# A change to a kernel

A Trainium2 kernel in raw Bass. Each change is traced through the code before it is run; then its result is given, and at the end why.

## The inputs

The reference program's inputs, by name, type and shape:

~~~text
x: float32 [8, 100, 256]
ctx_1024: float32 [8, 361, 256]
L0_xattn_Wq: float32 [256, 256]
L0_xattn_bq: float32 [256]
L0_xattn_Wk: float32 [256, 256]
L0_xattn_bk: float32 [256]
L0_xattn_Wv: float32 [256, 256]
L0_xattn_bv: float32 [256]
L0_xattn_Wp: float32 [256, 256]
L0_xattn_bp: float32 [256]
L0_ffn_ln_gamma: float32 [256]
L0_ffn_ln_beta: float32 [256]
L0_ffn_router_w: float32 [8, 256]
L0_ffn_gate_up_w: float32 [8, 1536, 256]
L0_ffn_down_w: float32 [8, 256, 768]
L0_ffn_shared_gate_up_w: float32 [512, 256]
L0_ffn_shared_down_w: float32 [256, 256]
L1_xattn_W: float32 [256, 256]
L1_xattn_b: float32 [256]
L1_ffn_router_w: float32 [8, 256]
L1_ffn_w1: float32 [8, 256, 1024]
L1_ffn_b1: float32 [8, 1024]
L1_ffn_w2: float32 [8, 1024, 256]
L1_ffn_b2: float32 [8, 256]
~~~

## The kernel

This version passes the check below. Parts that the changes do not touch are left out, as marked.

~~~python
import math
from collections import namedtuple
from contextlib import ExitStack
import numpy as np
import concourse.bass as bass
from concourse import mybir
NB, TOK, C = 8, 100, 256
KEYS = 361
HEADS = 16
HD = C // HEADS
KC = 2
P = 128
NE = 8
KCH = 3
KR = -(-KEYS // KCH)
KLAST = KEYS - (KCH - 1) * KR
FF0 = 768
FFS = 256
GU = 2 * FF0
FC0 = FF0 // P
EW = KC * GU + FC0 * C
TOPK = 2
TILES = (TOPK * NB * TOK + NE * (P - 1)) // P
SLOTS = TILES * P
FF1 = 1024
FC1 = FF1 // P
CAP = math.ceil(1.5 * NB * TOK / NE)
HALF = CAP // 2
ROWS1 = NE * CAP + NB * TOK
HG = HEADS // KC
KV = P + HG
NT = NB * TOK
HT = NT // 2
SHARED_ORDER = (1, 0)
EPS = 1e-5
MOMENTS = 3
BANK = 512
CONST = [("ident", P), ("headmask", KC * KV), ("earlier", P), ("ones", P), ("expert_m", NB * NE),
         ("tile_edge", NE * (TILES // 2)), ("tile_no", TILES), ("cap_base", NB * NE), ("spare_row", NB), ("minus_half", 1),
         ("zero", C)]
CONST_AT = {}
_at = 0
# ... lines 43 to 45 left out
CONST_W = _at
def constants():
    c = {n: np.zeros((P, w), np.float32) for n, w in CONST}
    c["ident"][:] = np.eye(P)
    part_head = np.arange(P) // HD
# ... lines 51 to 56 left out
    c["expert_m"][:] = np.tile(np.arange(NE) - NE, NB)
    c["tile_edge"][:] = np.tile(P * np.arange(TILES // 2), NE)
    c["tile_no"][:] = np.arange(TILES)
    c["cap_base"][:] = np.tile(CAP * np.arange(NE), NB)
    c["spare_row"][:] = NE * CAP + TOK * np.arange(NB)[None, :] + t[:, None]
    c["minus_half"][:] = -0.5
    return np.concatenate([c[n] for n, _ in CONST], axis=1)
def after(eng, sem, n):
    if isinstance(n, int) and n <= 0:
        return
    eng.wait_ge(sem, n)
def after_alone(eng, sem, n):
    after(eng, sem, n)
    if not isinstance(n, int):
        eng.nop(nofuse=True)
Beat = namedtuple("Beat", "n half pair")
def beat(j, k):
    return Beat(2 * j + k, k % 2, j + k // 2)
SEMS = """
x0_in x_in consts_in wk_in attn_w_in ctx_even ctx_odd small_in experts_in zeroed
moments0 rstd0 xn_ready xn_transposed xnT_ready
kq_done kq_biased kq_max kq_centered kq_exp v_done v_copied kq_sum kq_recip q_ready vr_ready
kv_done kvm_ready q_transposed qT_ready attn_done den_recip attn_scaled q_plus_bv o_ready o_transposed oT_ready
proj_done x_plus_bp x1_ready
moments1 rstd1 n1_ready moments2 rstd2 n2_ready scaled_by_gamma nrm_ready nrm_kept nrm_transposed nrmT_ready
zero_pad
logitsT_done logitsT_copied logits_done centred exponentials routing_step gap gap_exp both_hot rank_done rank_copied
tile_off slots_ready scattered
sh_up_done sh_silu sh_hid sh_down_done x1s_ready
xg_even xg_odd xg_transposed xgT_ready gu_done silu_done h_ready h_transposed hT_lo hT_hi down_done y_copied y_even y_odd
yg_even yg_odd wx_in ctx2_even ctx2_odd
comb1 x2_ready moments3 rstd3 xn3_ready xn3_transposed xn3T_ready
kT_done kT_ready vT_done vn_ready q1_done q1T_ready score_done score_max neg_max p_ready p_recip p_transposed pT_ready
av_done x3_ready moments4 rstd4 xn4_made xn4_ready xn4_transposed xn4T_ready
r_logitsT_done r_logitsT_copied r_logits_done r_centred r_exponentials r_hots r_rank_done
r_pick r_slots_ready r_scattered
w1_even w1_odd w2_even w2_odd xe_even xe_odd xe_transposed xeT_ready up1_done gelu_done down1_done yT_ready yT_transposed
y1_copied y1_even y1_odd z_even z_odd out_ready out_stored
""".split()
Sems = namedtuple("Sems", SEMS)
def two_layers(nc, x_d, ctx_d, proj_w_d, bias_d, rows_d, routers_d, shared_w_d, experts_d, wx_d, bx_d,
               w1_d, b1_d, w2_d, b2_d, consts_d, out_d):
    f32, u32, i32 = mybir.dt.float32, mybir.dt.uint32, mybir.dt.int32
    ACT, ALU, AX = mybir.ActivationFunctionType, mybir.AluOpType, mybir.AxisListType
    ds = bass.ds
    ctx = ExitStack()
    with ctx:
        def sb(name, cols, dt=f32, rows=P):
            return ctx.enter_context(nc.sbuf_tensor(name, [rows, cols], dt))
        s = Sems(*[ctx.enter_context(nc.semaphore(n)) for n in SEMS])
        xg_dram = nc.dram_tensor("rows_by_slot0", (SLOTS, C), f32, kind="Internal").ap()
        yg_dram = nc.dram_tensor("results_by_slot0", (SLOTS, C), f32, kind="Internal").ap()
        xe_dram = nc.dram_tensor("rows_by_slot1", (ROWS1, C), f32, kind="Internal").ap()
        ye_dram = nc.dram_tensor("results_by_slot1", (NE * CAP, C), f32, kind="Internal").ap()
        wres = sb("wres", NE * EW)
        LATE = 2
        class Region:
            def __init__(self, lo, hi, over=wres):
                self.at, self.hi, self.over = lo, hi, over
            def take(self, cols, rows=P):
                ap = self.over[0:rows, self.at:self.at + cols]
                self.at += cols
                assert self.at <= self.hi
                return ap
# ... lines 121 to 128 left out
        vr = ra.take(KCH * KC * KV, KR)
        rc = Region(0, NE * EW)
        wx = rc.take(KC * C)
        bx = rc.take(KC)
        ctxT2 = [rc.take(KC * KEYS) for _ in range(2)]
        kT = [rc.take(KC * KEYS) for _ in range(2)]
        v_nat = rc.take(KCH * C, KR)
        q1T = rc.take(KC * TOK)
        xn3 = rc.take(C, TOK)
        xn3T = rc.take(KC * TOK)
        p_sb = rc.take(KCH * KR, TOK)
        pT = rc.take(KCH * TOK, KR)
        yg = [rc.take(TOPK * C, TOK) for _ in range(2)]
        xn4 = rc.take(C, TOK)
        w1 = [rc.take(KC * FF1) for _ in range(2)]
        w2 = [rc.take(FC1 * C) for _ in range(2)]
        xe = [rc.take(2 * C, HALF) for _ in range(2)]
        xeT = rc.take(KC * CAP)
        hidT = rc.take(FC1 * CAP)
        yT = rc.take(KC * CAP)
        y1 = [rc.take(2 * C, HALF) for _ in range(2)]
        z_sb = [rc.take(C, TOK) for _ in range(2)]
        consts = sb("consts", CONST_W)
        def const(name, rows=P):
            at, w = CONST_AT[name]
            return consts[0:rows, at:at + w]
        x_sb = sb("x_sb", NB * C, rows=TOK)
        rows_sb = sb("rows_sb", NB * C, rows=TOK)
        rowsT = sb("rowsT", KC * NT)
        routers = sb("routers", 2 * KC * NE)
        b1 = sb("b1", NE * FC1)
        b2 = sb("b2", NE * KC)
        shared_w = sb("shared_w", KC * 2 * FFS + KC * C)
        sh_hT = sb("sh_hT", KC * NT)
        work = sb("work", 2 * C + KC * P + 3 * FF0 + 2 * C)
        rt = Region(0, work.shape[1], work)
        xg = [rt.take(C) for _ in range(2)]
        xgT = rt.take(KC * P)
        sg = rt.take(FF0)
        h_sb = rt.take(FF0)
# ... lines 169 to 198 left out
        be = {n: sb("rt_" + n, NB * NE, rows=TOK) for n in "cent exp probs eq eqm hot1 masked hot2 rows pick1 pick2".split()}
        tb = {n: sb("rt_" + n, NB, rows=TOK) for n in "max sum rec idx top1 top2 gap egap gden g1 g2 slot1 slot2 pos base kept raw rel relk w".split()}
        hots = sb("hots", (NB + 1) * NE, rows=TOK)
        rank = sb("rank", (NB + 1) * NE)
# ... lines 203 to 213 left out
        psum = ctx.enter_context(nc.psum_tensor("psum", [P, 8 * BANK], f32))
        def bank(n, cols=BANK, rows=P, at=0):
            return psum[0:rows, n * BANK + at:n * BANK + at + cols]
        ident = const("ident")
        def split(ap, n):
            return ap.rearrange("p (n m) -> p n m", n=n)
        def each(ap, m):
            return ap.unsqueeze(2).to_broadcast([ap.shape[0], ap.shape[1], m])
        def row(t, n, w=C):
            return t[:, ds(n * w, w)]
        def ctx_half(b):
            return (s.ctx_even, s.ctx_odd)[b.half]
        def run_beats(eng, step):
            def peeled(t):
                step(*[beat(0, t - back) if 0 <= t - back < NB else None for back in range(4)])
            for t in range(3):
                peeled(t)
            with eng.Fori(0, (NB - 3) // 2, 1) as j:
                for k in range(3, 5):
                    step(*[beat(j, k - back) for back in range(4)])
            for t in range(NB - 1, NB + 3):
                peeled(t)
        block = ctx.enter_context(nc.Block())
        @block.sync
        def _(sp):
            def load_ctx(b):
                sp.dma_start(split(ctxT[b.half], KC)[:, :, 0:KEYS],
                             ctx_d[ds(b.n, 1)].rearrange("b p (k n) -> (b p) k n", k=KC)).then_inc(ctx_half(b), 16)
            def load_weights(lo, hi, sem):
                at = slice(lo * KC * C, hi * KC * C)
                sp.dma_start(proj_w[:, at], proj_w_d[:, at]).then_inc(sem, 16)
# ... lines 245 to 251 left out
            def load_expert(n):
                sp.dma_start(wres[:, ds(n * EW, EW)], experts_d[ds(n, 1)].rearrange("e p n -> (e p) n")).then_inc(s.experts_in, 16)
# ... lines 254 to 267 left out
            def load_rows0(i):
                half = (s.xg_even, s.xg_odd)[i.half]
                sp.dma_start(xg[i.half], xg_dram[ds(i.n * P, P), :]).then_inc(half, 16)
            after(sp, s.scattered, 16 * TOPK * NB)
            load_rows0(beat(0, 0))
# ... lines 273 to 281 left out
            def load_ctx2(b):
                sp.dma_start(split(ctxT2[b.half], KC), ctx_d[ds(b.n, 1)].rearrange("b p (k n) -> (b p) k n", k=KC)).then_inc((s.ctx2_even, s.ctx2_odd)[b.half], 16)
            load_ctx2(beat(0, 0))
            load_ctx2(beat(0, 1))
            def load_w1(e):
                sp.dma_start(w1[e.half], w1_d[ds(e.n, 1)].rearrange("e p n -> (e p) n")).then_inc((s.w1_even, s.w1_odd)[e.half], 16)
            def load_w2(e):
                sp.dma_start(w2[e.half], w2_d[ds(e.n, 1)].rearrange("e p n -> (e p) n")).then_inc((s.w2_even, s.w2_odd)[e.half], 16)
# ... lines 290 to 296 left out
            def load_rows1(e):
                sp.dma_start(split(xe[e.half], 2), xe_dram[ds(e.n * CAP, CAP), :].rearrange("(m p) c -> p m c", p=HALF)).then_inc((s.xe_even, s.xe_odd)[e.half], 16)
            after(sp, s.r_scattered, 16 * NB)
            load_rows1(beat(0, 0))
            load_rows1(beat(0, 1))
            with sp.Fori(0, NE // 2 - 1, 1) as j:
                for k in range(2):
                    e = beat(j, k)
                    after(sp, s.xe_transposed, e.n + 1)
                    load_rows1(beat(j, k + 2))
                    after(sp, s.up1_done, FC1 * (e.n + 1))
                    load_w1(beat(j, k + 2))
                    after(sp, s.down1_done, e.n + 1)
                    load_w2(beat(j, k + 2))
            for n in range(NB):
                after(sp, s.out_ready, n + 1)
                sp.dma_start(out_d[n, :, :], row(x_sb, n)).then_inc(s.out_stored, 16)
            sp.wait_ge(s.out_stored, 16 * NB)
        @block.gpsimd
        def _(pool):
            def tt(out, a, b, op):
                return nc.gpsimd.tensor_tensor(out, a, b, op)
            after(pool, s.consts_in, 16)
            zeros = const("zero")
            pool.dma_start(xg_dram.rearrange("(p s) c -> p s c", p=P),
                           zeros.unsqueeze(1).to_broadcast([P, SLOTS // P, C])).then_inc(s.zeroed, 16)
            pool.dma_start(xe_dram[0:NE * CAP, :].rearrange("(p s) c -> p s c", p=NE * CAP // 10),
                           zeros[0:NE * CAP // 10, :].unsqueeze(1).to_broadcast([NE * CAP // 10, 10, C])).then_inc(s.zeroed, 16)
            def inverse_deviation(kind, n, steps, rstd_sem):
                after(pool, steps, MOMENTS * (n + 1))
                tt(rstd[kind][:, :], ve[kind][:, :], const("minus_half", TOK), ALU.pow).then_inc(rstd_sem, 1)
            def beat_a(a, b, c, d):
                if c:
                    after(pool, s.x1_ready, c.n)
                    tt(xbp, row(x_sb, c.n), rows4[0:TOK, C:2 * C], ALU.add).then_inc(s.x_plus_bp, 1)
                if b:
                    after(pool, s.kq_recip, b.n + 1)
                    after(pool, s.q_transposed, b.n)
                    tt(split(q_sb, HEADS), split(kqe[0:TOK, 3 * C:4 * C], HEADS),
                       each(kq_r[0:TOK, 3 * HEADS:4 * HEADS], HD), ALU.mult).then_inc(s.q_ready, 1)
                    after(pool, s.o_ready, b.n)
                    pool.wait_ge(s.q_ready, b.n + 1)
                    tt(q_bv, q_sb, rows4[0:TOK, 0:C], ALU.add).then_inc(s.q_plus_bv, 1)
                if d:
                    inverse_deviation(2, d.n, s.moments2, s.rstd2)
                if a and a.n is not NB - 1:
                    inverse_deviation(0, a.n + 1, s.moments0, s.rstd0)
                if d:
                    after(pool, s.n2_ready, d.n + 1)
                    tt(n2, n2, rows4[0:TOK, 2 * C:3 * C], ALU.mult).then_inc(s.scaled_by_gamma, 1)
                    after(pool, s.nrmT_ready, d.n + 1)
                    pool.wait_ge(s.scaled_by_gamma, d.n + 1)
                    tt(nrm, n2, rows4[0:TOK, 3 * C:4 * C], ALU.add).then_inc(s.nrm_ready, 1)
                if a:
                    after(pool, s.kq_max, a.n + 1)
                    tt(split(kq, 4 * HEADS), split(kq, 4 * HEADS), each(kq_m[:, :], HD), ALU.subtract).then_inc(s.kq_centered, 1)
                if c:
                    inverse_deviation(1, c.n, s.moments1, s.rstd1)
            after(pool, s.consts_in, 16)
            inverse_deviation(0, 0, s.moments0, s.rstd0)
            after(pool, s.x_in, 16)
            after(pool, s.attn_w_in, 16 * 4)
            run_beats(pool, beat_a)
            pool.wait_ge(s.zeroed, 32)
            pool.wait_ge(s.nrm_kept, NB)
            pool.wait_ge(s.slots_ready, 2)
            for n in range(NB):
                for k in range(TOPK):
                    nc.gpsimd.indirect_dma_start(
                        out=xg_dram, out_offset=bass.IndirectOffsetOnAxis(ap=slots0[:, k * NB + n:k * NB + n + 1], axis=0),
                        in_=rows_sb[:, n * C:(n + 1) * C], in_offset=None).then_inc(s.scattered, 16)
            after(pool, s.y_even, 16 * (TILES // 2 + 1))
            after(pool, s.y_odd, 16 * (TILES // 2 + 1))
            after(pool, s.down_done, TILES)
            for n in range(NB):
                b = beat(0, n)
                after(pool, s.x2_ready, n - 1)
                for k in range(TOPK):
                    nc.gpsimd.indirect_dma_start(
                        out=yg[b.half][:, k * C:(k + 1) * C], out_offset=None, in_=yg_dram,
                        in_offset=bass.IndirectOffsetOnAxis(ap=slots0[:, k * NB + n:k * NB + n + 1], axis=0)
                    ).then_inc((s.yg_even, s.yg_odd)[b.half], 16)
                inverse_deviation(3, n, s.moments3, s.rstd3)
                if n:
                    inverse_deviation(4, n - 1, s.moments4, s.rstd4)
            inverse_deviation(4, NB - 1, s.moments4, s.rstd4)
            pool.wait_ge(s.zeroed, 32)
            pool.wait_ge(s.xn4_ready, NB)
            pool.wait_ge(s.r_slots_ready, 2)
            for n in range(NB):
                nc.gpsimd.indirect_dma_start(
                    out=xe_dram, out_offset=bass.IndirectOffsetOnAxis(ap=slots1[:, n:n + 1], axis=0),
                    in_=rows_sb[:, n * C:(n + 1) * C], in_offset=None).then_inc(s.r_scattered, 16)
            after(pool, s.y1_even, 16 * (NE // 2 + 1))
            after(pool, s.y1_odd, 16 * (NE // 2 + 1))
            for n in range(NB):
                b = beat(0, n)
                after(pool, s.out_ready, n - 1)
                nc.gpsimd.indirect_dma_start(
                    out=z_sb[b.half], out_offset=None, in_=ye_dram,
                    in_offset=bass.IndirectOffsetOnAxis(ap=slots1[:, NB + n:NB + n + 1], axis=0)
                ).then_inc((s.z_even, s.z_odd)[b.half], 16)
        @block.scalar
        def _(act):
            def copy(out, in_):
                return nc.scalar.copy(out, in_)
            act.dma_start(x_sb[:, 0:C], x_d[:, 0:C]).then_inc(s.x0_in, 16)
            act.dma_start(consts[:, :], consts_d).then_inc(s.consts_in, 16)
            act.dma_start(x_sb[:, C:], x_d[:, C:]).then_inc(s.x_in, 16)
            for counted in (s.nrmT_ready, s.xn4T_ready):
                act.sem_inc(counted, 1)
            for counted in (s.y_even, s.y_odd, s.y1_even, s.y1_odd):
                act.sem_inc(counted, 16)
            def beat_a(a, b, c, d):
                if a:
                    after(act, s.xn_transposed, a.n + 1)
                    after(act, s.kq_done, a.n)
                    copy(split(xnT, KC)[:, :, 0:TOK], split(bank(4, KC * TOK), KC)).then_inc(s.xnT_ready, 1)
                if c:
                    after(act, s.o_transposed, c.n + 1)
# ... lines 417 to 429 left out
                if d:
                    after(act, s.nrm_ready, d.n + 1)
                    copy(row(rows_sb, d.n), nrm).then_inc(s.nrm_kept, 1)
                    after(act, s.nrm_transposed, d.n + 1)
                    copy(split(rowsT[:, :], KC)[:, :, ds(d.n * TOK, TOK)], split(bank(4, KC * TOK), KC)).then_inc(s.nrmT_ready, 1)
# ... lines 435 to 445 left out
            act.wait_ge(s.gap, 1)
            nc.scalar.activation(tb["egap"][:, :], tb["gap"][:, :], ACT.Exp).then_inc(s.gap_exp, 1)
            act.wait_ge(s.nrm_kept, NB)
            for m, h in enumerate(SHARED_ORDER):
# ... lines 450 to 453 left out
            def tile(i, last):
                for j3 in range(3):
                    after(act, s.gu_done, 3 * i.n + j3 + 1)
                    after(act, s.h_ready, 3 * i.n + j3 - 2)
                    nc.scalar.activation(sg[:, j3 * C:(j3 + 1) * C], bank(j3, C), ACT.Silu).then_inc(s.silu_done, 1)
                if last:
                    result(last)
                after(act, s.h_transposed, 2 * i.n + 2)
                after(act, s.down_done, i.n)
                copy(hT[:, FF0 // 2:], bank(4, FF0 // 2)).then_inc(s.hT_hi, 1)
            def result(i):
                stored = (s.y_even, s.y_odd)[i.half]
                after(act, s.down_done, i.n + 1)
                after(act, stored, 16 * (i.pair + 1))
                copy(y_sb[i.half], bank(5, C)).then_inc(s.y_copied, 1)
                act.wait_ge(s.y_copied, i.n + 1)
                act.dma_start(yg_dram[ds(i.n * P, P), :], y_sb[i.half]).then_inc(stored, 16)
# ... lines 471 to 520 left out
            def expert(e, last):
                for j8 in range(FC1):
                    after(act, s.up1_done, FC1 * e.n + j8 + 1)
                    after(act, s.down1_done, e.n)
                    nc.scalar.activation(hidT[:, j8 * CAP:(j8 + 1) * CAP], bank(j8 % 3, CAP), ACT.Gelu,
                                         bias=b1[:, ds(e.n * FC1 + j8, 1)]).then_inc(s.gelu_done, 1)
                if last:
                    result1(last)
            def result1(e):
                stored = (s.y1_even, s.y1_odd)[e.half]
                after(act, s.yT_transposed, e.n + 1)
                after(act, stored, 16 * (e.pair + 1))
                copy(y1[e.half], bank(6, 2 * C, HALF)).then_inc(s.y1_copied, 1)
                act.wait_ge(s.y1_copied, e.n + 1)
                act.dma_start(ye_dram[ds(e.n * CAP, CAP), :].rearrange("(m p) c -> p m c", p=HALF),
                              split(y1[e.half], 2)).then_inc(stored, 16)
# ... lines 537 to 543 left out
        def _(dve):
            def tt(out, a, b, op):
                return nc.vector.tensor_tensor(out, a, b, op)
            def reduce(out, in_, op):
                return nc.vector.tensor_reduce(out, in_, AX.X, op)
            def moments(kind, b, src, steps):
                nc.vector.bn_stats(bn[kind][:, :], src).then_inc(steps, 1)
                after_alone(dve, steps, MOMENTS * b.n + 1)
                nc.vector.bn_aggr(mv[kind][:, :], bn[kind][:, :]).then_inc(steps, 1)
                dve.wait_ge(steps, MOMENTS * b.n + 2)
                nc.vector.tensor_scalar(ve[kind][:, :], mv[kind][:, 1:2], EPS, None, ALU.add).then_inc(steps, 1)
            def normalise(kind, b, out, src, rstd_sem):
                dve.wait_ge(rstd_sem, b.n + 1)
                return nc.vector.tensor_scalar(out, src, mv[kind][:, 0:1], rstd[kind][:, :], ALU.subtract, ALU.mult)
            def first_norm_moments(b):
                moments(0, b, row(x_sb, b.n), s.moments0)
            def first_norm(b):
                after(dve, s.xn_transposed, b.n)
                normalise(0, b, xn, row(x_sb, b.n), s.rstd0).then_inc(s.xn_ready, 1)
            for t in ctxT:
                nc.vector.memset(split(t, KC)[:, :, KEYS:KCH * KR], 0.0).then_inc(s.zero_pad, 1)
# ... lines 565 to 573 left out
            def beat_a(a, b, c, d):
                nxt = Beat(a.n + 1, 1 - a.half, None) if a and a.n is not NB - 1 else None
                if c:
                    after(dve, s.attn_done, c.n + 1)
# ... lines 578 to 586 left out
                if b:
# ... lines 588 to 596 left out
                    for g in range(KC):
                        per_head = split(kq_r[:, 0:KCH * HEADS], KCH)[:, :, g * HG:(g + 1) * HG]
                        tt(vr_v[:, :, g, 0:P].rearrange("p c (h d) -> p c h d", h=HG),
                           split(v_sb, KCH)[:, :, g * P:(g + 1) * P].rearrange("p c (h d) -> p c h d", h=HG),
                           per_head.unsqueeze(3).to_broadcast([KR, KCH, HG, HD]), ALU.mult)
                        last = nc.vector.tensor_copy(vr_v[:, :, g, P:KV], per_head)
                    last.then_inc(s.vr_ready, 1)
                if d:
                    normalise(1, d, n1, row(x_sb, d.n), s.rstd1).then_inc(s.n1_ready, 1)
                    dve.wait_ge(s.n1_ready, d.n + 1)
                    moments(2, d, n1, s.moments2)
                if nxt:
                    first_norm_moments(nxt)
                if b:
                    after(dve, s.kv_done, b.n + 1)
                    tt(kvm, bank(6, KC * KV), const("headmask"), ALU.mult).then_inc(s.kvm_ready, 1)
                if d:
                    after(dve, s.nrm_ready, d.n)
# ... lines 615 to 620 left out
                if c:
                    after(dve, s.proj_done, c.n + 1)
                    after(dve, s.x_plus_bp, c.n + 1)
                    if a:
                        after(dve, s.v_copied, a.n + 1)
                    tt(row(x_sb, c.n), bank(3, C, TOK, at=C), xbp, ALU.add).then_inc(s.x1_ready, 1)
                    after_alone(dve, s.x1_ready, c.n + 1)
                    moments(1, c, row(x_sb, c.n), s.moments1)
                if nxt:
                    first_norm(nxt)
            run_beats(dve, beat_a)
            steps = [0]
            def then(ins):
                steps[0] += 1
                ins.then_inc(s.routing_step, 1)
                dve.wait_ge(s.routing_step, steps[0])
            def by_token(n):
                return split(be[n][:, :], NB)
            def probabilities(logits_sem, centred, exponentials):
                after(dve, logits_sem, 1)
                logits = split(bank(2, NB * NE, TOK), NB)
                then(reduce(tb["max"][:, :], logits, ALU.max))
                tt(by_token("cent"), logits, each(tb["max"][:, :], NE), ALU.subtract).then_inc(centred, 1)
                after(dve, exponentials, 1)
                then(reduce(tb["sum"][:, :], by_token("exp"), ALU.add))
                then(nc.vector.reciprocal(tb["rec"][:, :], tb["sum"][:, :]))
                then(tt(by_token("probs"), by_token("exp"), each(tb["rec"][:, :], NE), ALU.mult))
            expert_m = split(const("expert_m", TOK), NB)
            def first_largest(src, top, hot):
                then(reduce(tb[top][:, :], by_token(src), ALU.max))
                then(tt(by_token("eq"), by_token(src), each(tb[top][:, :], NE), ALU.is_equal))
                then(tt(by_token("eqm"), by_token("eq"), expert_m, ALU.mult))
                then(reduce(tb["idx"][:, :], by_token("eqm"), ALU.min))
                then(tt(by_token(hot), expert_m, each(tb["idx"][:, :], NE), ALU.is_equal))
            probabilities(s.logits_done, s.centred, s.exponentials)
            first_largest("probs", "top1", "hot1")
            then(nc.vector.scalar_tensor_tensor(be["masked"][:, :], be["hot1"][:, :], -4.0, be["probs"][:, :], ALU.mult, ALU.add))
            first_largest("masked", "top2", "hot2")
            tt(hots[:, 0:NB * NE], be["hot1"][:, :], be["hot2"][:, :], ALU.add).then_inc(s.both_hot, 1)
            tt(tb["gap"][:, :], tb["top2"][:, :], tb["top1"][:, :], ALU.subtract).then_inc(s.gap, 1)
            after(dve, s.gap_exp, 1)
            then(nc.vector.tensor_scalar(tb["gden"][:, :], tb["egap"][:, :], 1.0, None, ALU.add))
            then(nc.vector.reciprocal(tb["g1"][:, :], tb["gden"][:, :]))
            then(tt(tb["g2"][:, :], tb["egap"][:, :], tb["g1"][:, :], ALU.mult))
            after(dve, s.rank_done, 1)
            nc.vector.tensor_copy(rank[:, :], bank(3, (NB + 1) * NE)).then_inc(s.rank_copied, 1)
            dve.wait_ge(s.rank_copied, 1)
            then(tt(split(over_edge[:, :], NE), each(rank[:, NB * NE:], TILES // 2), split(const("tile_edge"), NE), ALU.is_gt))
            then(reduce(tiles_n[:, :], split(over_edge[:, :], NE), ALU.add))
            then(nc.vector.tensor_tensor_scan(tiles_scan[:, :], tiles_n[:, :], zero8[:, :], 0.0, ALU.add, ALU.add))
            then(tt(first_tile[:, :], tiles_scan[:, :], tiles_n[:, :], ALU.subtract))
            then(nc.vector.tensor_scalar(base_row[:, :], first_tile[:, :], float(P), None, ALU.mult))
            then(tt(by_token("rows"), split(rank[0:TOK, 0:NB * NE], NB),
                    base_row[0:TOK, :].unsqueeze(1).to_broadcast([TOK, NB, NE]), ALU.add))
            for k, (hot, pick, slot) in enumerate((("hot1", "pick1", "slot1"), ("hot2", "pick2", "slot2"))):
                then(tt(be[pick][:, :], be["rows"][:, :], be[hot][:, :], ALU.mult))
                then(reduce(tb[slot][:, :], by_token(pick), ALU.add))
                nc.vector.tensor_copy(slots0[:, k * NB:(k + 1) * NB], tb[slot][:, :]).then_inc(s.slots_ready, 1)
            then(tt(split(tile_cmp[:, :], TILES), each(const("tile_no", 1), NE),
                    tiles_scan[0:1, :].unsqueeze(1).to_broadcast([1, TILES, NE]), ALU.is_ge))
            then(reduce(tile_expert[:, :], split(tile_cmp[:, :], TILES), ALU.add))
            nc.vector.tensor_scalar(tile_off[:, :], tile_expert[:, :], float(NE - 1), float(EW), ALU.min, ALU.mult).then_inc(s.tile_off, 1)
            for m, h in enumerate(SHARED_ORDER):
                for g in range(KC):
                    after(dve, s.sh_silu, KC * m + g + 1)
                    tt(sh_hT[:, g * NT + h * HT:g * NT + (h + 1) * HT], sh_sg[:, g * HT:(g + 1) * HT],
                       bank(4 * h + 2 * g + 1, HT), ALU.mult).then_inc(s.sh_hid, 1)
            for n in range(NB):
                after(dve, s.sh_down_done, n + 1)
                tt(row(x_sb, n), bank(n % 4, C, TOK), row(x_sb, n), ALU.add).then_inc(s.x1s_ready, 1)
            def next_rows(i):
                after(dve, s.xg_transposed, i.n + 1)
                after(dve, s.gu_done, 3 * i.n)
                nc.vector.tensor_copy(xgT, bank(6, KC * P)).then_inc(s.xgT_ready, 1)
            def tile(i, nxt):
                after(dve, s.h_transposed, 2 * i.n)
                for j3 in range(3):
                    after(dve, s.silu_done, 3 * i.n + j3 + 1)
                    tt(h_sb[:, j3 * C:(j3 + 1) * C], sg[:, j3 * C:(j3 + 1) * C], bank(j3, C, at=C), ALU.mult).then_inc(s.h_ready, 1)
                after(dve, s.h_transposed, 2 * i.n + 1)
                after(dve, s.down_done, i.n)
                nc.vector.tensor_copy(hT[:, 0:FF0 // 2], bank(3, FF0 // 2)).then_inc(s.hT_lo, 1)
                if nxt:
                    next_rows(nxt)
            next_rows(beat(0, 0))
            tile(beat(0, 0), beat(0, 1))
            with dve.Fori(0, TILES // 2 - 1, 1) as j:
                for k in range(1, 3):
                    tile(beat(j, k), beat(j, k + 1))
            tile(beat(0, TILES - 1), None)
            def beat_c(a, b, c, nxt):
                if b:
                    after(dve, s.score_done, b.n + 1)
                    reduce(p_max[:, :], bank(6, KEYS, TOK), ALU.max).then_inc(s.score_max, 1)
                    dve.wait_ge(s.score_max, b.n + 1)
                    nc.vector.tensor_scalar(p_neg[:, :], p_max[:, :], -1.0 / math.sqrt(C), None, ALU.mult).then_inc(s.neg_max, 1)
                if nxt:
                    gathered = (s.yg_even, s.yg_odd)[nxt.half]
                    after(dve, gathered, 32 * (nxt.pair + 1))
                    after(dve, s.x1s_ready, NB)
                    y = yg[nxt.half]
                    nc.vector.scalar_tensor_tensor(row(x_sb, nxt.n), y[:, 0:C], tb["g1"][:, ds(nxt.n, 1)], row(x_sb, nxt.n),
                                                   ALU.mult, ALU.add).then_inc(s.comb1, 1)
                    dve.wait_ge(s.comb1, nxt.n + 1)
                    nc.vector.scalar_tensor_tensor(row(x_sb, nxt.n), y[:, C:2 * C], tb["g2"][:, ds(nxt.n, 1)], row(x_sb, nxt.n),
                                                   ALU.mult, ALU.add).then_inc(s.x2_ready, 1)
                    after_alone(dve, s.x2_ready, nxt.n + 1)
                    moments(3, nxt, row(x_sb, nxt.n), s.moments3)
                if a:
                    after(dve, s.vT_done, a.n + 1)
# ... lines 731 to 733 left out
                    nc.vector.tensor_copy(v_nat[0:KLAST, full:], bank(2, C, KLAST, at=full)).then_inc(s.vn_ready, 1)
                if nxt:
                    after(dve, s.xn3_transposed, nxt.n)
                    normalise(3, nxt, xn3, row(x_sb, nxt.n), s.rstd3).then_inc(s.xn3_ready, 1)
                if b:
                    after(dve, s.p_ready, b.n + 1)
                    nc.vector.reciprocal(p_rec[:, :], p_sum[:, :]).then_inc(s.p_recip, 1)
                    dve.wait_ge(s.p_recip, b.n + 1)
                    after(dve, s.av_done, b.n + 1)
                    nc.vector.scalar_tensor_tensor(row(x_sb, b.n), bank(7, C, TOK), p_rec[:, :], row(x_sb, b.n),
                                                   ALU.mult, ALU.add).then_inc(s.x3_ready, 1)
                    after_alone(dve, s.x3_ready, b.n + 1)
                    moments(4, b, row(x_sb, b.n), s.moments4)
                    after(dve, s.xn4_transposed, b.n)
                    normalise(4, b, xn4, row(x_sb, b.n), s.rstd4).then_inc(s.xn4_made, 1)
                    dve.wait_ge(s.xn4_made, b.n + 1)
                    nc.vector.tensor_copy(row(rows_sb, b.n), xn4).then_inc(s.xn4_ready, 1)
            beat_c(beat(0, 0), None, None, beat(0, 0))
            beat_c(beat(0, 1), beat(0, 0), None, beat(0, 1))
# ... lines 753 to 758 left out
            nc.vector.tensor_copy(hots[:, 0:NB * NE], be["hot1"][:, :]).then_inc(s.r_hots, 1)
            then(tt(be["pick2"][:, :], be["hot1"][:, :], const("cap_base", TOK), ALU.mult))
            then(reduce(tb["base"][:, :], by_token("pick2"), ALU.add))
            after(dve, s.r_rank_done, 1)
            tt(be["pick1"][:, :], be["hot1"][:, :], bank(3, NB * NE, TOK), ALU.mult).then_inc(s.r_pick, 1)
            dve.wait_ge(s.r_pick, 1)
            then(reduce(tb["pos"][:, :], by_token("pick1"), ALU.add))
            then(nc.vector.tensor_scalar(tb["kept"][:, :], tb["pos"][:, :], float(CAP), None, ALU.is_lt))
            then(tt(tb["raw"][:, :], tb["base"][:, :], tb["pos"][:, :], ALU.add))
            then(tt(tb["rel"][:, :], tb["raw"][:, :], const("spare_row", TOK), ALU.subtract))
            then(tt(tb["relk"][:, :], tb["rel"][:, :], tb["kept"][:, :], ALU.mult))
            tt(slots1[:, 0:NB], tb["relk"][:, :], const("spare_row", TOK), ALU.add).then_inc(s.r_slots_ready, 1)
            nc.vector.scalar_tensor_tensor(slots1[:, NB:], tb["pos"][:, :], float(CAP - 1), tb["base"][:, :],
                                           ALU.min, ALU.add).then_inc(s.r_slots_ready, 1)
            then(tt(tb["w"][:, :], tb["top1"][:, :], tb["kept"][:, :], ALU.mult))
            def next_rows1(e):
                after(dve, s.xe_transposed, e.n + 1)
                after(dve, s.up1_done, FC1 * e.n)
                nc.vector.tensor_copy(xeT, bank(5, KC * CAP)).then_inc(s.xeT_ready, 1)
            def down1(e):
                after(dve, s.down1_done, e.n + 1)
                for g in range(KC):
                    nc.vector.tensor_scalar(yT[:, g * CAP:(g + 1) * CAP], bank(3 + g, CAP), b2[:, ds(e.n * KC + g, 1)], None,
                                            ALU.add).then_inc(s.yT_ready, 1)
            dve.wait_ge(s.small_in, 16 * 4)
            next_rows1(beat(0, 0))
            with dve.Fori(0, NE - 1, 1) as j:
                e, nxt = Beat(j, 0, 0), Beat(j + 1, 0, 0)
                next_rows1(nxt)
                down1(e)
            down1(beat(0, NE - 1))
            for n in range(NB):
                b = beat(0, n)
                after(dve, (s.z_even, s.z_odd)[b.half], 16 * (b.pair + 1))
                nc.vector.scalar_tensor_tensor(row(x_sb, n), z_sb[b.half], tb["w"][:, n:n + 1], row(x_sb, n),
                                               ALU.mult, ALU.add).then_inc(s.out_ready, 1)
        @block.tensor
        def _(pe):
            mm, tr = nc.tensor.matmul, nc.tensor.transpose
            def weight(n, k):
                return proj_w[:, (n * KC + k) * C:(n * KC + k + 1) * C]
            def keys(half, k, c):
                return split(ctxT[half], KC)[:, k, c * KR:(c + 1) * KR]
            def transpose_rows(bank_no, src, rows=TOK):
                for g in range(KC):
                    last = tr(bank(bank_no, rows, at=g * rows), src[:, g * P:(g + 1) * P], ident[0:rows, 0:rows])
                return last
            pe.wait_ge(s.zero_pad, 5)
            pe.wait_ge(s.wk_in, 16)
            def values(a, c3):
                for k in range(KC):
                    last = mm(bank(2, C, KR, at=c3 * C), keys(a.half, k, c3), weight(2, k), start=k == 0, stop=k == KC - 1)
                return last
            def beat_a(a, b, c, d):
                if a:
                    after(pe, ctx_half(a), 16 * (a.pair + 1))
                    after(pe, s.kq_biased, a.n)
                    for c3 in range(KCH):
# ... lines 817 to 819 left out
                    if isinstance(a.n, int):
                        after(pe, s.attn_w_in, 16 * 4)
                        after(pe, s.consts_in, 16)
                        if a.n >= 4:
                            after(pe, s.nrmT_ready, a.n - 2)
# ... lines 825 to 873 left out
            def route(which, logitsT_done, logitsT_copied, logits_done):
                for h in range(2):
                    for k in range(KC):
                        last = mm(bank(h, HT, NE), routers[:, (which * KC + k) * NE:(which * KC + k + 1) * NE],
                                  rowsT[:, k * NT + h * HT:k * NT + (h + 1) * HT], start=k == 0, stop=k == KC - 1)
                    last.then_inc(logitsT_done, 1)
                after(pe, logitsT_copied, 2)
                for n in range(NB):
                    last = tr(bank(2, NE, TOK, at=n * NE), logitsT[:, n * TOK:(n + 1) * TOK], ident[0:NE, 0:NE])
                last.then_inc(logits_done, 1)
            def ranks(done):
                for n in range(NB):
                    mm(bank(3, (NB - n) * NE, at=(n + 1) * NE), const("ones", TOK),
                       hots[:, n * NE:(n + 1) * NE].unsqueeze(1).to_broadcast([TOK, NB - n, NE]),
                       start=n == 0, stop=False, skip_group_check=True)
                last = mm(bank(3, (NB + 1) * NE), const("earlier", TOK), hots[:, :], start=False, stop=True, skip_group_check=True)
                last.then_inc(done, 1)
            after(pe, s.nrmT_ready, NB + 1)
            after(pe, s.small_in, 16 * 4)
            route(0, s.logitsT_done, s.logitsT_copied, s.logits_done)
            def shared_up(h):
                for g in range(KC):
                    for part in range(2):
                        o = bank(4 * h + 2 * g + part, HT)
                        for k in range(KC):
                            at = k * 2 * FFS + part * FFS + g * P
                            last = mm(o, shared_w[:, at:at + P], rowsT[:, k * NT + h * HT:k * NT + (h + 1) * HT], start=k == 0, stop=k == KC - 1)
                    last.then_inc(s.sh_up_done, 1)
# ... lines 902 to 906 left out
            for n in range(NB):
# ... lines 908 to 912 left out
                last.then_inc(s.sh_down_done, 1)
            def rows_in(i):
                after(pe, (s.xg_even, s.xg_odd)[i.half], 16 * (i.pair + 1))
                after(pe, s.xgT_ready, i.n)
                transpose_rows(6, xg[i.half], P).then_inc(s.xg_transposed, 1)
            def gate_up(i):
                off = pe.value_load(tile_off[0:1, ds(i.n, 1)], min_val=0, max_val=(NE - 1) * EW)
                after(pe, s.xgT_ready, i.n + 1)
                for j3 in range(3):
                    after(pe, s.h_ready, 3 * i.n + j3 - 2)
                    for k in range(KC):
                        last = mm(bank(j3), xgT[:, k * P:(k + 1) * P], wres[:, ds(off + (k * GU + j3 * BANK), BANK)], start=k == 0, stop=k == KC - 1)
                    last.then_inc(s.gu_done, 1)
                return off
            def down(i):
                off = pe.value_load(tile_off[0:1, ds(i.n, 1)], min_val=0, max_val=(NE - 1) * EW)
                after(pe, s.hT_lo, i.n + 1)
                after(pe, s.hT_hi, i.n + 1)
                for k in range(FC0):
                    last = mm(bank(5, C), hT[:, k * P:(k + 1) * P], wres[:, ds(off + (KC * GU + k * C), C)], start=k == 0, stop=k == FC0 - 1)
                last.then_inc(s.down_done, 1)
            def transpose_hidden(i):
                for half in range(2):
                    after(pe, (s.hT_lo, s.hT_hi)[half], i.n)
                    for m in range(FC0 // 2):
                        k = half * (FC0 // 2) + m
                        after(pe, s.h_ready, 3 * i.n + k // 2 + 1)
                        last = tr(bank(3 + half, P, at=m * P), h_sb[:, k * P:(k + 1) * P], ident)
                    last.then_inc(s.h_transposed, 1)
            after(pe, s.tile_off, 1)
            after(pe, s.experts_in, 16 * NE)
            after(pe, s.x1s_ready, NB)
            rows_in(beat(0, 0))
            gate_up(beat(0, 0))
            transpose_hidden(beat(0, 0))
            rows_in(beat(0, 1))
            with pe.Fori(0, TILES // 2 - 1, 1) as j:
                for k in range(1, 3):
                    gate_up(beat(j, k))
                    down(beat(j, k - 1))
                    transpose_hidden(beat(j, k))
                    rows_in(beat(j, k + 1))
            gate_up(beat(0, TILES - 1))
            down(beat(0, TILES - 2))
            transpose_hidden(beat(0, TILES - 1))
            down(beat(0, TILES - 1))
            after(pe, s.wx_in, 32)
            def beat_c(a, b, c):
                if b:
                    after(pe, s.xn3_ready, b.n + 1)
                    after(pe, s.xn4T_ready, b.n)
                    transpose_rows(4, xn3).then_inc(s.xn3_transposed, 1)
                if a:
                    after(pe, (s.ctx2_even, s.ctx2_odd)[a.half], 16 * (a.pair + 1))
                    after(pe, s.kT_ready, KC * a.n)
                    for g in range(KC):
                        for k in range(KC):
                            last = mm(bank(g, KEYS), wx[:, k * C + g * P:k * C + (g + 1) * P], ctxT2[a.half][:, k * KEYS:(k + 1) * KEYS],
                                      start=k == 0, stop=k == KC - 1)
                    last.then_inc(s.kT_done, 1)
# ... lines 973 to 1025 left out
            def rows_in1(e):
                after(pe, (s.xe_even, s.xe_odd)[e.half], 16 * (e.pair + 1))
                after(pe, s.xeT_ready, e.n)
                for k in range(KC):
                    for m in range(2):
                        last = tr(bank(5, HALF, at=k * CAP + m * HALF), xe[e.half][:, m * C + k * P:m * C + (k + 1) * P], ident[0:HALF, 0:HALF])
                last.then_inc(s.xe_transposed, 1)
            def rows_out1(e):
                after(pe, s.yT_ready, KC * (e.n + 1))
                for m in range(2):
                    for g in range(KC):
                        last = tr(bank(6, P, HALF, at=m * C + g * P), yT[:, g * CAP + m * HALF:g * CAP + (m + 1) * HALF], ident)
                last.then_inc(s.yT_transposed, 1)
            def expert(e, last_e, nxt):
                after(pe, (s.w1_even, s.w1_odd)[e.half], 16 * (e.pair + 1))
                after(pe, s.xeT_ready, e.n + 1)
                for j8 in range(FC1):
                    after(pe, s.gelu_done, FC1 * e.n + j8 - 2)
                    for k in range(KC):
                        last = mm(bank(j8 % 3, CAP), w1[e.half][:, k * FF1 + j8 * P:k * FF1 + (j8 + 1) * P], xeT[:, k * CAP:(k + 1) * CAP],
                                  start=k == 0, stop=k == KC - 1)
                    last.then_inc(s.up1_done, 1)
                if last_e:
                    rows_out1(last_e)
                if nxt:
                    rows_in1(nxt)
                after(pe, (s.w2_even, s.w2_odd)[e.half], 16 * (e.pair + 1))
                after(pe, s.yT_ready, KC * e.n)
                for j8 in range(FC1):
                    after(pe, s.gelu_done, FC1 * e.n + j8 + 1)
                    for g in range(KC):
                        last = mm(bank(3 + g, CAP), w2[e.half][:, j8 * C + g * P:j8 * C + (g + 1) * P], hidT[:, j8 * CAP:(j8 + 1) * CAP],
                                  start=j8 == 0, stop=j8 == FC1 - 1)
                last.then_inc(s.down1_done, 1)
# ... lines 1060 to 1064 left out
            expert(beat(0, NE - 1), beat(0, NE - 2), None)
            after(pe, s.y1_copied, NE - 1)
            rows_out1(beat(0, NE - 1))
def _chunks(w):
    k, n = w.shape
    return w.reshape(k // P, P, n).transpose(1, 0, 2).reshape(P, -1)
def kernel(**inputs):
# ... lines 1072 to 1078 left out
    wide = lambda rows: _np.tile(_np.concatenate([a[n] for n in rows])[None, :], (P, 1))
# ... lines 1080 to 1098 left out
    args = [nc.dram_tensor("in_" + k, v.shape, _mybir.dt.from_np(v.dtype), kind="ExternalInput").ap() for k, v in arrays.items()]
    out = nc.dram_tensor("out_0", (NB, TOK, C), _mybir.dt.float32, kind="ExternalOutput").ap()
# ... lines 1101 to 1104 left out
~~~

## The check

Each version is built for the chip and then run in the instruction-level simulator with its race detector on. The run must end, and the outputs must be finite and agree with the reference within bounds. A version can fail by a data race, a semaphore race, a deadlock, NaN or inf, wrong values, a read of memory that it has not written, or a refusal by the build. The simulator fills memory that was never written with NaN and refuses most reads of bytes that still belong to an earlier tile.

## Change 1, to the kernel above

~~~diff
--- before.py
+++ after.py
@@ -147,7 +147,7 @@
         hidT = rc.take(FC1 * CAP)
         yT = rc.take(KC * CAP)
         y1 = [rc.take(2 * C, HALF) for _ in range(2)]
-        z_sb = [rc.take(C, TOK) for _ in range(2)]
+        z_sb = rc.take(NB * C, TOK)
         consts = sb("consts", CONST_W)
         def const(name, rows=P):
             at, w = CONST_AT[name]
@@ -316,12 +316,6 @@
         def _(pool):
             def tt(out, a, b, op):
                 return nc.gpsimd.tensor_tensor(out, a, b, op)
-            after(pool, s.consts_in, 16)
-            zeros = const("zero")
-            pool.dma_start(xg_dram.rearrange("(p s) c -> p s c", p=P),
-                           zeros.unsqueeze(1).to_broadcast([P, SLOTS // P, C])).then_inc(s.zeroed, 16)
-            pool.dma_start(xe_dram[0:NE * CAP, :].rearrange("(p s) c -> p s c", p=NE * CAP // 10),
-                           zeros[0:NE * CAP // 10, :].unsqueeze(1).to_broadcast([NE * CAP // 10, 10, C])).then_inc(s.zeroed, 16)
             def inverse_deviation(kind, n, steps, rstd_sem):
                 after(pool, steps, MOMENTS * (n + 1))
                 tt(rstd[kind][:, :], ve[kind][:, :], const("minus_half", TOK), ALU.pow).then_inc(rstd_sem, 1)
@@ -354,6 +348,11 @@
                     inverse_deviation(1, c.n, s.moments1, s.rstd1)
             after(pool, s.consts_in, 16)
             inverse_deviation(0, 0, s.moments0, s.rstd0)
+            zeros = const("zero")
+            pool.dma_start(xg_dram.rearrange("(p s) c -> p s c", p=P),
+                           zeros.unsqueeze(1).to_broadcast([P, SLOTS // P, C])).then_inc(s.zeroed, 16)
+            pool.dma_start(xe_dram[0:NE * CAP, :].rearrange("(p s) c -> p s c", p=NE * CAP // 10),
+                           zeros[0:NE * CAP // 10, :].unsqueeze(1).to_broadcast([NE * CAP // 10, 10, C])).then_inc(s.zeroed, 16)
             after(pool, s.x_in, 16)
             after(pool, s.attn_w_in, 16 * 4)
             run_beats(pool, beat_a)
@@ -391,9 +390,8 @@
             after(pool, s.y1_odd, 16 * (NE // 2 + 1))
             for n in range(NB):
                 b = beat(0, n)
-                after(pool, s.out_ready, n - 1)
                 nc.gpsimd.indirect_dma_start(
-                    out=z_sb[b.half], out_offset=None, in_=ye_dram,
+                    out=z_sb[:, n * C:(n + 1) * C], out_offset=None, in_=ye_dram,
                     in_offset=bass.IndirectOffsetOnAxis(ap=slots1[:, NB + n:NB + n + 1], axis=0)
                 ).then_inc((s.z_even, s.z_odd)[b.half], 16)
         @block.scalar
@@ -697,11 +695,11 @@
                 for j3 in range(3):
                     after(dve, s.silu_done, 3 * i.n + j3 + 1)
                     tt(h_sb[:, j3 * C:(j3 + 1) * C], sg[:, j3 * C:(j3 + 1) * C], bank(j3, C, at=C), ALU.mult).then_inc(s.h_ready, 1)
+                if nxt:
+                    next_rows(nxt)
                 after(dve, s.h_transposed, 2 * i.n + 1)
                 after(dve, s.down_done, i.n)
                 nc.vector.tensor_copy(hT[:, 0:FF0 // 2], bank(3, FF0 // 2)).then_inc(s.hT_lo, 1)
-                if nxt:
-                    next_rows(nxt)
             next_rows(beat(0, 0))
             tile(beat(0, 0), beat(0, 1))
             with dve.Fori(0, TILES // 2 - 1, 1) as j:
@@ -790,7 +788,7 @@
             for n in range(NB):
                 b = beat(0, n)
                 after(dve, (s.z_even, s.z_odd)[b.half], 16 * (b.pair + 1))
-                nc.vector.scalar_tensor_tensor(row(x_sb, n), z_sb[b.half], tb["w"][:, n:n + 1], row(x_sb, n),
+                nc.vector.scalar_tensor_tensor(row(x_sb, n), z_sb[:, n * C:(n + 1) * C], tb["w"][:, n:n + 1], row(x_sb, n),
                                                ALU.mult, ALU.add).then_inc(s.out_ready, 1)
         @block.tensor
         def _(pe):
@@ -944,14 +942,14 @@
             after(pe, s.x1s_ready, NB)
             rows_in(beat(0, 0))
             gate_up(beat(0, 0))
+            rows_in(beat(0, 1))
             transpose_hidden(beat(0, 0))
-            rows_in(beat(0, 1))
             with pe.Fori(0, TILES // 2 - 1, 1) as j:
                 for k in range(1, 3):
                     gate_up(beat(j, k))
+                    rows_in(beat(j, k + 1))
                     down(beat(j, k - 1))
                     transpose_hidden(beat(j, k))
-                    rows_in(beat(j, k + 1))
             gate_up(beat(0, TILES - 1))
             down(beat(0, TILES - 2))
             transpose_hidden(beat(0, TILES - 1))
~~~

### Trace

1. Hunks in diff order.
 - `z_sb`: two [100, 256] halves become one [100, 2048] buffer in region `rc`, over `wres`.
 - gpsimd start: the two zero-fill DMAs (`zeroed`, `xg_dram`, `xe_dram`) move below `inverse_deviation(0, 0, ...)`.
 - gpsimd tail: `after(pool, s.out_ready, n - 1)` goes; the gather writes columns n*256 to n*256+255; `z_even`/`z_odd` stay.
 - vector `tile`: `next_rows(nxt)` (bank 6 to `xgT`) moves ahead of the `hT_lo` copy (bank 3).
 - vector tail: reads the new `z_sb` slice.
 - tensor: `rows_in` (bank 6) moves ahead of `transpose_hidden` in the prologue, and ahead of `down` and `transpose_hidden` in the loop.

2. Does the wider buffer fit? EW = 2*1536 + 6*256 = 4608, so `rc` ends at 36864. Takes before `z_sb`: 512+2+1444+1444+768+200+256+200+363+300+1024+256 = 6769; w1 and w2 give 14961; xe, xeT, hidT, yT, y1 give 18809. `z_sb` ends at 20857, inside the assert, and no SBUF is added. The extra columns 19321 to 20856 lie in expert 4's weights. Their readers are tile matmuls, and the pool passed `after(pool, s.down_done, TILES)` long before. No printed take of `rc` lies above.

3. Does the zero-fill move starve anyone? `inverse_deviation(0, 0, ...)` waits for `moments0` >= 3, which comes from row 0's vector steps, and those need no zeroed DRAM. `consts_in` is awaited just above. Both scatters still stand behind `pool.wait_ge(s.zeroed, 32)`, the total of both DMAs, so a partial count cannot pass it.

4. Can the tile loop deadlock? TILES = 2616 // 128 = 20, so the loop does tiles 1 to 18.
 - First trip: PE runs `rows_in(0)`, `gate_up(0)`, `rows_in(1)`, `transpose_hidden(0)`. `rows_in(1)` needs `xgT_ready` >= 1, given by `next_rows(0)`. Vector tile 0 makes `h_ready` 1 to 3, then `next_rows(1)` needs `xg_transposed` >= 2 and `gu_done` >= 3; both are earlier on PE than `transpose_hidden(0)`.
 - Middle, i = 9: PE does `gate_up(9)`, `rows_in(10)`, `down(8)`, `transpose_hidden(9)`. `rows_in(10)` needs `xgT_ready` >= 10, already needed by `gate_up(9)`. `down(8)` needs `hT_lo` >= 9, from vector tile 8, whose inputs `h_transposed` >= 17 and `down_done` >= 8 precede `gate_up(9)` on PE.
 - Last: `rows_in(19)` falls in trip 18; tile 19 has no `nxt`.
The sync lines feeding `xg` for later tiles are left out. On the printed lines there is no cycle.

5. Are bank 6 and `xgT` still guarded? `rows_in(i)` overwrites bank 6 only after `xgT_ready` >= i, so copy i-1 is complete. The copy into `xgT` waits `gu_done` >= 3*i, so `gate_up(i-1)` has finished reading. `hT_lo` keeps its `h_transposed` and `down_done` waits. Banks 3, 4 and 5 keep their own guards.

6. What did the removed wait protect besides the two buffers? Old run: gather 2 waited for `out_ready` >= 1, and that vector step stood behind `z_even` >= 16. So gather 0 was complete before gather 2 was issued; likewise 3 after 1, up to 7 after 5. Each semaphore had one gather in flight.

7. New run: after the two `y1` waits, all eight gathers are issued with nothing between them. Gathers 0, 2, 4, 6 each add 16 to `z_even`; 1, 3, 5, 7 to `z_odd`. Vector waits for 16*(pair+1): n=0 for 16, n=2 for 32, n=4 for 48, n=6 for 64. Can 16 be reached without gather 0 being complete? The Trainium skill's page on DMA says the sixteen engines finish independently, each posting +1, and that with two DMAs in flight on one semaphore the wait for the first can be filled by the second's early completions. For example, 12 from gather 0 plus 4 from gather 2 makes 16, while part of `z_sb[:, 0:256]` is unwritten by the gather.

8. Does queue order rescue it? Same issuer, but the Trainium skill says nothing orders DMAs across the 16 engines. Separate columns remove the overwrite but not the ambiguous count. Only the final waits at 64 name a full total; those at 16, 32 and 48 on each parity can be met by different increments.

9. Other indices: slice [100, 256] matches `row(x_sb, n)`, and slots1 columns NB+n are unchanged; legal.

10. Weighing: space, zero fill and tile reorder close on printed lines. The fault is at the tail: intermediate waits on `z_even` and `z_odd` with several gathers in flight. The unordered read of `z_sb` follows from the same waits, so the ambiguous semaphore is met first. The forecast is a semaphore race.

Verdict before the run: it fails with a semaphore race (chance of passing: 6 in 100).

### Result

The version failed with a semaphore race.

~~~text
SemaphoreRace: DVE (I-2214) waits for semaphore $244 z_even >= 16, which can be met by Pool (I-601) (incremented it to 16) and also by Pool (I-619) (incremented it to 64): on hardware the wait may pass after either.
~~~

## Trying a fix

Step 7 already found this fault. In the message, DVE I-2214 is the wait of `n=0`, `z_even >= 16`; Pool I-601, reaching 16, is gather 0, and Pool I-619, reaching 64, is gather 6. The waits at 32 and 48, and those on `z_odd`, share it.

~~~diff
--- before.py
+++ after.py
@@ -786,7 +786,7 @@
                 down1(e)
             down1(beat(0, NE - 1))
+            for gathered in (s.z_even, s.z_odd):
+                after(dve, gathered, 16 * (NB // 2))
             for n in range(NB):
-                b = beat(0, n)
-                after(dve, (s.z_even, s.z_odd)[b.half], 16 * (b.pair + 1))
                 nc.vector.scalar_tensor_tensor(row(x_sb, n), z_sb[:, n * C:(n + 1) * C], tb["w"][:, n:n + 1], row(x_sb, n),
                                                ALU.mult, ALU.add).then_inc(s.out_ready, 1)
~~~

Four gathers on each semaphore give 64 in all, so a wait for 64 needs every increment, whatever their order. All eight gathers stay in flight in their own columns. No gather waits for `out_ready`, so the vector engine's two waits close no cycle, and no semaphore or buffer is added. The first combine now waits for all gathers. What remains is a second fault hidden behind the first, and the printed guards make that unlikely. Chance of passing: 93 in 100.

The patched version passed the check.

The run confirms that both full-count waits clear the race and that no second fault shows; the patched version was not run on a chip. The patch cures the fault, but with more order than needed: row 0's combine waits for all eight gathers, so combines no longer overlap later gathers. The try says of the other waits that "those on `z_odd`, share it"; that holds at 16, 32 and 48, while its 64 was already the full total.

## Why change 1 failed

The rule comes from the Trainium skill's DMA page: sixteen engines each post +1 independently, so with several DMAs in flight on one semaphore, an intermediate value does not say which has landed. Before the change, `after(pool, s.out_ready, n - 1)` kept one gather in flight per semaphore. A chip could read `z_sb` columns not yet landed; the page reports stale partitions in such a case on trn2. This kernel was not run there.

The trace in hindsight. The forecast was right, by the real cause. Step 7 decided it, resting on step 6, which showed what the removed wait had protected.

One number is false, in step 4: "`rows_in(19)` falls in trip 18". The `Fori` makes TILES // 2 - 1 = 9 trips of two tiles, so it falls in the ninth, at tile 18. The label "First trip" there is loose too: the four calls it lists stand before the `Fori`.

Step 10's "so the ambiguous semaphore is met first" was a guess; the message confirms the class. Step 3 took the row 0 moments on trust, since the lines that issue them are left out, as are the `xg` loads for later tiles in step 4. The patched version passes with the moved zero fill, the tile reorder and the wider `z_sb` together, which settles those doubts for the simulator, though no run tested any of these hunks alone.

To carry over. When a wait that paced DMAs is removed because each now has its own buffer, check whether it also kept one DMA in flight per semaphore; after that, if the DMAs are issued with nothing between them, only a wait for the full total of the DMAs in flight on that semaphore is sound.
